# A change to a kernel

A Trainium2 kernel in raw Bass. Each change is traced through the code before it is run; then its result is given, and at the end why.

## The inputs

From the reference program:

~~~python
kernel_name = 'mk_conv_seq_d2_conv_nchw256_r2_6fe9de'
~~~

The reference program's inputs, by name, type and shape:

~~~text
x: float32 [8, 128, 32, 32]
L0_conv_norm_w: float32 [128]
L0_conv_norm_b: float32 [128]
L0_conv_wq: float32 [128, 128]
L0_conv_bq: float32 [128]
L0_conv_wk: float32 [128, 128]
L0_conv_bk: float32 [128]
L0_conv_wv: float32 [128, 128]
L0_conv_bv: float32 [128]
L0_conv_wp: float32 [128, 128]
L0_conv_bp: float32 [128]
L1_conv_w1: float32 [49, 32]
L1_conv_b1: float32 [32]
L1_conv_w2: float32 [32, 3]
L1_conv_b2: float32 [3]
L1_conv_wr: float32 [128, 128]
~~~

## The kernel

This version passes the check below. Parts that the changes do not touch are left out, as marked.

~~~python
from contextlib import ExitStack
import numpy as np
import concourse.bass as bass
from concourse import mybir
F32 = mybir.dt.float32
F32R = mybir.dt.float32r
ALU = mybir.AluOpType
ACT = mybir.ActivationFunctionType
AX = mybir.AxisListType
B, C, SIDE = 8, 128, 32
N = SIDE * SIDE
P = 128
HALF = 512
TILES = N // P
GROUPS = 16
GN_EPS = 1e-6
SCALE = float(C) ** -0.5
TAPS = 7
NK = TAPS * TAPS
KEPS = 1e-8
NZ = 7
CH = 16 * NZ
NF = (NK + 1) // 2
UA = 2 * CH + 2 * NF
UB = 4 * NZ
UR = UA + TILES * UB
UW = TILES * UA + UB
HID = 32
T_U1, T_U2, T_PR, T_EX, T_COS = 0, HALF, 2 * HALF, 2 * HALF + 2 * P, 2 * HALF + 2 * P + 2 * CH
T_END = T_COS + N
K_MID, K_LO, K_ROWS = 32, 64, 96
LO = 64
M_EYE, M_AVG, M_MASK, M_SEL = 0, P, 2 * P, 2 * P + 16
M_XY = M_SEL + K_ROWS
M_ONES = M_XY + 2
M_MEAN = M_ONES + NK
M_SELT = M_MEAN + 1
M_END = M_SELT + K_ROWS
ML_P2, ML_P = 0, 1
ML_ABS, ML_BIG = 3, 5
ML_TINY, ML_RB = 6, 7
ML_S, ML_A = 8, 10
ML_SQ, ML_N2, ML_NR = 12, 14, 15
ML_M, ML_D = 16, 17
ML_GE = 18
ML_SC, ML_SGN = 20, 22
ML_NN, ML_RN = 23, 24
ML_UV = 25
ML_LAM, ML_L2 = 27, 28
ML_E, ML_K, ML_RS = 29, 30, 31
ML_END = 32
GAM = 2 * NZ * CH
def shape_tables():
# ... lines 54 to 81 left out
    for hl in range(4):
        for w in range(SIDE):
            ana[hl * SIDE + w, TILES * UA + hl * NZ:TILES * UA + (hl + 1) * NZ] = z[w]
    syn = np.zeros((P, T_END))
    for w in range(16):
        for q in range(NZ):
            syn[w * NZ + q, T_U1 + w:T_U1 + HALF:16] = -z[:, q]
            syn[w * NZ + q, T_U2 + w * SIDE:T_U2 + (w + 1) * SIDE] = -z[:, q]
    for c in range(2):
        for hl in range(16):
            for a in range(NZ):
                for q in range(NZ):
                    v = z[16 * c + hl, a]
                    syn[hl * NZ + q, T_PR + c * P + a * NZ + q] = v
                    for half in (0, LO):
                        syn[half + a * NZ + q, T_EX + c * CH + hl * NZ + q] = -v
    for third in (0, K_MID, K_LO):
        syn[third:third + NF, T_COS:T_COS + N] = \
            np.stack([np.outer(d[a], d[b]).real.ravel() for a, b in centre])
    g1 = np.stack([np.einsum("rs,w->swr", o[a], d[b]).real.reshape(NZ, -1) for a, b in taps])
# ... lines 102 to 105 left out
    gam = np.zeros((K_ROWS, GAM + NK * NK))
    for third in (0, K_MID, K_LO):
        gam[third:third + NF] = g
    misc = np.zeros((P, M_END))
# ... lines 110 to 113 left out
    for i, (a, b) in enumerate(taps):
        for third in (0, K_MID, K_LO):
            misc[i, M_SEL + third + min(i, NK - 1 - i)] = 1
            t = b * TAPS + a
# ... lines 118 to 124 left out
def attention_filter_kernel(nc, x, norm_w, norm_b, wq, bq, wk, bk, wv, bv, wp, bp, w1, b1, w2, b2,
# ... lines 126 to 128 left out
    with ExitStack() as ctx:
        def sb(name, shape, dt=F32):
            return ctx.enter_context(nc.sbuf_tensor(name, shape, dt))
        def sem(name):
            return ctx.enter_context(nc.semaphore(name))
        X = sb("X", [P, B * N])
        T = sb("T", [P, N])
        HNH, HNL = sb("HNH", [P, N], F32R), sb("HNL", [P, N], F32R)
        QH, QL = sb("QH", [P, N], F32R), sb("QL", [P, N], F32R)
        KH, KL = sb("KH", [P, N], F32R), sb("KL", [P, N], F32R)
        VH, VL = sb("VH", [P, TILES, P], F32R), sb("VL", [P, TILES, P], F32R)
        E = sb("E", [P, 4 * N])
        ETH = sb("ETH", [P, 2 * TILES * HALF], F32R)
        ETL = sb("ETL", [P, 2 * TILES * HALF], F32R)
        XTH, XTL = sb("XTH", [P, TILES, P], F32R), sb("XTL", [P, TILES, P], F32R)
        R = sb("R", [P, B * UR])
        ANH, ANL = sb("ANH", [P, UW], F32R), sb("ANL", [P, UW], F32R)
        SYN = sb("SYN", [P, T_END])
        MISC = sb("MISC", [P, M_END])
        WRAW = E[:, 0:5 * P].rearrange("p (i c) -> p i c", i=5)
        WT = E[:, 5 * P:9 * P].rearrange("p (i c) -> p i c", i=4)
        WPT = E[:, 9 * P:10 * P]
        WH, WL = sb("WH", [P, 4, P], F32R), sb("WL", [P, 4, P], F32R)
        VEC = sb("VEC", [P, 6])
        BQS, BVP = sb("BQS", [P, 1]), sb("BVP", [P, 1])
        STAT = sb("STAT", [P, 12])
        MV = sb("MV", [P, 2])
        GM, GD, GS = sb("GM", [P, 1]), sb("GD", [P, 1]), sb("GS", [P, 1])
        GA, GB = sb("GA", [P, 1]), sb("GB", [P, 1])
        MINUS_HALF, ONE = sb("MINUS_HALF", [P, 1]), sb("ONE", [P, 1])
        UNUSED = sb("UNUSED", [P, 1])
        NMX, RS, RI = sb("NMX", [P, 2]), sb("RS", [P, 4]), sb("RI", [P, 4])
# ... lines 161 to 163 left out
        ML = sb("ML", [NK, ML_END, B])
        FR = R[:, :].rearrange("p (b u) -> p b u", b=B)[:, :, 2 * CH:2 * CH + 2 * NF]
        K = sb("K", [NK, B])
        K3 = sb("K3", [K_ROWS, 2 * B], F32R)
        PS = ctx.enter_context(nc.psum_tensor("PS", [P, 8 * HALF], F32))
        eye = MISC[:, M_EYE:M_EYE + P]
        avg = MISC[:, M_AVG:M_AVG + P]
        QI, KI, VI, RI_ = 0, 1, 2, 3
        def s_bank(t):
            return PS[:, (t % 2) * N:(t % 2 + 1) * N]
        def bank(i, n=HALF, parts=P):
            return PS[0:parts, i * HALF:i * HALF + n]
        ET_BANK, PV_BANK, MISC_BANK = 4, 6, 7
        GN1_AT, GN2_AT, W1S_AT = 256, 288, 320
        LAST_PV_BANK, LAST_U_BANK = 0, 1
        MIX_BANK = (5, 7)
        at = [0]
        def carve(n):
            a = at[0]
            at[0] += n
            return ETH[:, a:a + n], ETL[:, a:a + n]
        SYH, SYL = carve(T_END)
        RTH, RTL = carve(4 * P)
        V3 = carve(P)[0]
        VTH, VTL = carve(4 * P)
        GH, GL = carve(4 * CH)
        ZH, ZL = carve(N)
        KB = carve(P)[0]
# ... lines 192 to 194 left out
        KHAT, KX, ZF, GF = E[:, 0:N], E[:, N:2 * N], E[:, 2 * N:3 * N], E[:, 3 * N:3 * N + 4 * CH]
        RST = T[:, 0:4 * P]
        R3S = T[0:NK, 4 * P:5 * P]
        G3S = T[0:NK, 7 * P:8 * P]
        GC = T[0:CH, 5 * P:5 * P + B * 4 * NZ]
        G3C = E[0:NK, 3 * N + 4 * CH:3 * N + 4 * CH + B * NK]
        names = """
            d_x0 d_xs d_w d_w2 d_vec d_misc d_ana d_syn d_mlp d_gam d_out
            g_one p_wt v_wpt v_wt p_bvp v_bvp v_bqs a_wh v_wl a_ah g_al v_w2r p_w1s v_w1s a_root
            v_st p_gn1 p_gn2 v_gn g_gn v_t a_hh v_hl g_hl
            p_q a_qh v_ql p_k a_kh v_kl p_v a_vh v_vl
            p_s v_mx a_exp v_ri g_scl p_tr a_hi v_lo
            p_pv v_x1 g_x1 p_xt a_xh v_xl p_u a_ur
            v_m2 a_mag p_c25 v_c25 p_hid v_hid p_par v_ml v_n2 a_nr a_lam v_ex a_ex p_sum v_k p_k3 a_k3 v_k3
            g_g3z a_gam g_gam p_g v_g a_sh v_syl
            g_rst p_rt a_rth v_rtl p_r3 a_r3 v_g3s p_v3 a_v3h v_v3l v_gf a_gh v_gl p_vt a_vth v_vtl
            a_kbh p_kh a_kh2 g_kx p_z v_z a_zh g_zl p_o v_o""".split()
        s = {n: sem(n) for n in names}
        block = ctx.enter_context(nc.Block())
        def passes(hi1, lo1, hi2, lo2):
            return ((hi1, hi2), (hi1, lo2), (lo1, hi2))
        def attention(run, eng):
            run(0, True, False, True)
            with eng.Fori(1, B - 1) as b:
                run(b, True, True, True)
            run(B - 1, True, True, False)
            run(B, False, True, False)
        def synthesis(first, step, eng):
            first()
            step(0, 3)
            with eng.Fori(1, B - 3) as i:
                step(i, 3)
            for i in range(B - 3, B):
                step(i, B - 1 - i)
        def is_later(n):
            return not isinstance(n, int) or n > 0
        @block.sync
        def _(sp):
            sp.dma_start(MISC[:], misc).then_inc(s["d_misc"], 16)
            for i, w in ((0, wq), (1, wk), (4, wr)):
                sp.dma_start(WRAW[:, i, :], w).then_inc(s["d_w"], 16)
            sp.wait_ge(s["d_vec"], 16 * 6)
            sp.dma_start(R[:, 0:UW], ana).then_inc(s["d_ana"], 16)
            sp.dma_start(W1[:], w1).then_inc(s["d_mlp"], 16)
            sp.dma_start(B1[:], b1.rearrange("(c a) -> c a", a=1)).then_inc(s["d_mlp"], 16)
            sp.dma_start(W2[:], w2).then_inc(s["d_mlp"], 16)
            sp.dma_start(B2[:], b2.rearrange("(a c) -> a c", a=1).broadcast_to([NK, 3]))\
                .then_inc(s["d_mlp"], 16)
            for b in range(1, B):
                sp.dma_start(X[:, b * N:(b + 1) * N], x_v[b]).then_inc(s["d_xs"], 16)
            sp.dma_start(SYN[:], syn).then_inc(s["d_syn"], 16)
            sp.wait_ge(s["p_tr"], 2 * TILES * B)
            sp.dma_start(E[0:K_ROWS, 0:GAM + NK * NK], gam).then_inc(s["d_gam"], 16)
            with sp.Fori(0, B) as b:
                sp.wait_ge(s["v_o"], 2 * b + 2)
                sp.dma_start(out_v[:, bass.ds(b, 1), :], X[:, bass.ds(b * N, N)])\
                    .then_inc(s["d_out"], 16)
            sp.wait_ge(s["d_out"], 16 * B)
        @block.tensor
        def _(pe):
            def mm(o, a, b_, start, stop):
                return pe.matmul(o, a, b_, start=start, stop=stop)
            pe.wait_ge(s["d_misc"], 16)
            def group_norm_mean(n, bk_):
                pe.wait_ge(s["v_st"], 3 * n + 3)
                mm(bank(bk_)[:, GN1_AT:GN1_AT + 1], avg, MV[:, 0:1], True, True).then_inc(s["p_gn1"], 1)
            def group_norm_variance(n, bk_):
                pe.wait_ge(s["v_gn"], 8 * n + 3)
                mm(bank(bk_)[:, GN2_AT:GN2_AT + 1], avg, GD[:], True, True).then_inc(s["p_gn2"], 1)
            group_norm_mean(0, PV_BANK)
            pe.wait_ge(s["d_w"], 16 * 3)
            pe.wait_ge(s["d_w2"], 16 * 2)
            for slot, i in enumerate((0, 1, 3, 4)):
                ins = pe.transpose(bank(MISC_BANK)[:, slot * P:(slot + 1) * P], WRAW[:, i, :], eye)
            ins.then_inc(s["p_wt"], 1)
            group_norm_variance(0, PV_BANK)
            pe.wait_ge(s["v_wpt"], 1)
            pe.wait_ge(s["v_gn"], 4)
            pe.wait_ge(s["d_vec"], 16 * 6)
            mm(bank(PV_BANK)[:, 0:P], WRAW[:, 2, :], WPT, True, True)
            mm(bank(PV_BANK)[:, P:P + 1], WPT, VEC[:, 4:5], True, True).then_inc(s["p_bvp"], 1)
            def project(w, done, base):
                for h in range(2):
                    o = PS[:, base + h * HALF:base + (h + 1) * HALF]
                    for n, (a, r) in enumerate(passes(WH[:, w, :], WL[:, w, :],
                                                      HNH[:, h * HALF:(h + 1) * HALF],
                                                      HNL[:, h * HALF:(h + 1) * HALF])):
                        ins = mm(o, a, r, n == 0, n == 2)
                    ins.then_inc(s[done], 1)
            def scores(b, t):
                q0 = slice(t * P, (t + 1) * P)
                for n, (a, r) in enumerate(passes(QH[:, q0], QL[:, q0], KH, KL)):
                    for h in range(2):
                        ins = mm(s_bank(t)[:, h * HALF:(h + 1) * HALF], a,
                                 r[:, h * HALF:(h + 1) * HALF], n == 0, n == 2)
                ins.then_inc(s["p_s"], 1)
            def transposes(b, t):
                pe.wait_ge(s["g_scl"], TILES * b + t + 1)
                for k in range(2):
                    if is_later(b) or t > 0:
                        pe.wait_ge(s["v_lo"], 2 * (TILES * b + t) + k - 1)
                    for j in range(4):
                        c0 = (t % 4) * N + (4 * k + j) * P
                        ins = pe.transpose(bank(ET_BANK + k)[:, j * P:(j + 1) * P],
                                           E[:, c0:c0 + P], eye)
                    ins.then_inc(s["p_tr"], 1)
            def values(b, h, c, pv=PV_BANK):
                if c == 0:
                    pe.wait_ge(s["v_lo"], 16 * b + 8 * h + 8)
                    if pv == PV_BANK and (is_later(b) or h > 0):
                        pe.wait_ge(s["v_x1"], 2 * b + h)
                if h == 0 and c == 0:
                    pe.wait_ge(s["v_vl"], 2 * b + 1)
                if h == 0 and c == 2:
                    pe.wait_ge(s["v_vl"], 2 * b + 2)
                for j in (2 * c, 2 * c + 1):
                    e0 = (h * TILES + j) * HALF
                    for n, (a, r) in enumerate(passes(VH[:, j, :], VL[:, j, :],
                                                      ETH[:, e0:e0 + HALF], ETL[:, e0:e0 + HALF])):
                        ins = mm(bank(pv), a, r, j == 0 and n == 0, j == TILES - 1 and n == 2)
                if c == 3:
                    ins.then_inc(s["p_pv"], 1)
            def x1_transposes(p, h):
                pe.wait_ge(s["v_x1"], 2 * p + h + 1)
                for j in range(4):
                    c0 = h * HALF + j * P
                    ins = pe.transpose(bank(MISC_BANK)[:, j * P:(j + 1) * P], T[:, c0:c0 + P], eye)
                ins.then_inc(s["p_xt"], 1)
            def project_v(b, h):
                for j in range(4):
                    t0 = (4 * h + j) * P
                    for n, (a, r) in enumerate(passes(HNH[:, t0:t0 + P], HNL[:, t0:t0 + P],
                                                      WH[:, VI, :], WL[:, VI, :])):
                        ins = mm(bank(MISC_BANK)[:, j * P:(j + 1) * P], a, r, n == 0, n == 2)
                ins.then_inc(s["p_v"], 1)
            def in_tile(t, o):
                rows = slice(TILES * UA, UW)
                for n, (a, r) in enumerate(passes(XTH[:, t, :], XTL[:, t, :],
                                                  ANH[:, rows], ANL[:, rows])):
                    ins = mm(o[:, UA + t * UB:UA + (t + 1) * UB], a, r, n == 0, n == 2)
                return ins
            def over_tiles(t, o):
                cols = slice(t * UA, (t + 1) * UA)
                for n, (a, r) in enumerate(passes(XTH[:, t, :], XTL[:, t, :],
                                                  ANH[:, cols], ANL[:, cols])):
                    mm(o[:, 0:UA], a, r, t == 0 and n == 0, t == TILES - 1 and n == 2)
            def analysis(p):
                pe.wait_ge(s["v_xl"], 2 * p + 2)
                pe.wait_ge(s["g_al"], 1)
                for t in range(TILES // 2):
                    in_tile(t, bank(MISC_BANK))
                for t in range(TILES):
                    over_tiles(t, bank(MISC_BANK))
                for t in range(TILES // 2, TILES):
                    ins = in_tile(t, bank(MISC_BANK))
                ins.then_inc(s["p_u"], 1)
            def rt(n):
                pe.wait_ge(s["g_rst"], 2 * n + 2)
                if is_later(n):
                    pe.wait_ge(s["v_rtl"], n)
                else:
                    pe.wait_ge(s["v_lo"], 2 * TILES * B)
                for i in range(4):
                    ins = pe.transpose(bank(4)[0:CH, i * P:(i + 1) * P],
                                       RST[:, i * CH:(i + 1) * CH], eye)
                ins.then_inc(s["p_rt"], 1)
            def r3(n, after_mix=True):
                pe.wait_ge(s["v_rtl"], n + 1)
                pe.wait_ge(s["v_syl"], 1)
                if after_mix:
                    pe.wait_ge(s["v_o"], 2 * n - 3)
                m = 0
                for c in range(2):
                    w = slice(T_PR + c * P, T_PR + (c + 1) * P)
                    d_ = slice((2 + c) * P, (3 + c) * P)
                    for a, r in passes(SYH[0:CH, w], SYL[0:CH, w], RTH[0:CH, d_], RTL[0:CH, d_]):
                        ins = mm(bank(5)[:, 0:P], a, r, m == 0, m == 5)
                        m += 1
                ins.then_inc(s["p_r3"], 1)
            def v3(n):
                pe.wait_ge(s["a_r3"], n + 1)
                pe.wait_ge(s["v_g3s"], n + 1)
                mm(bank(5)[:, P:2 * P], G3S, R3S, True, True).then_inc(s["p_v3"], 1)
            def vt(n):
                pe.wait_ge(s["v_gl"], n + 1)
                for i in range(4):
                    d_ = slice(i * P, (i + 1) * P)
                    g = slice(i * CH, (i + 1) * CH)
                    jobs = list(passes(GH[0:CH, g], GL[0:CH, g], RTH[0:CH, d_], RTL[0:CH, d_]))
                    if i >= 2:
                        if i == 2:
                            pe.wait_ge(s["v_v3l"], n + 1)
                        w = slice(T_EX + (i - 2) * CH, T_EX + (i - 1) * CH)
                        jobs += [(SYH[:, w], V3), (SYL[0:NK, w], V3[0:NK, :])]
                    for m, (a, r) in enumerate(jobs):
                        ins = mm(bank(6)[0:CH, d_], a, r, m == 0, m == len(jobs) - 1)
                ins.then_inc(s["p_vt"], 1)
            def khat(n, h):
                if h == 0:
                    pe.wait_ge(s["v_syl"], 2)
                    pe.wait_ge(s["a_kbh"], n + 1)
                if is_later(n):
                    pe.wait_ge(s["a_kh2"], 2 * n + h - 1)
                w = slice(T_COS + h * HALF, T_COS + (h + 1) * HALF)
                mm(bank(2 + h), KB[0:K_ROWS, :], SYH[0:K_ROWS, w], True, True)\
                    .then_inc(s["p_kh"], 1)
            def z(b, h):
                pe.wait_ge(s["v_vtl"], b + 1)
                jobs = []
                d_ = slice((2 + h) * P, (3 + h) * P)
                for a, r in passes(VTH[0:CH, d_], VTL[0:CH, d_], SYH[0:CH, T_U2:T_U2 + HALF],
                                   SYL[0:CH, T_U2:T_U2 + HALF]):
                    jobs.append((bank(h), a, r))
                w = slice(T_U1 + h * 256, T_U1 + (h + 1) * 256)
                grid = bank(h).rearrange("c (h w) -> c h w", w=SIDE)
                for i in range(2):
                    d_ = slice(i * P, (i + 1) * P)
                    for a, r in passes(VTH[0:CH, d_], VTL[0:CH, d_], SYH[0:CH, w], SYL[0:CH, w]):
                        jobs.append((grid[:, :, 16 * i:16 * (i + 1)], a,
                                     r.rearrange("c (h w) -> c h w", w=16)))
                for m, (o, a, r) in enumerate(jobs):
                    ins = mm(o, a, r, m == 0, m == len(jobs) - 1)
                ins.then_inc(s["p_z"], 1)
            def mix(b, h):
                pe.wait_ge(s["g_zl"], 2 * b + h + 1)
                if is_later(b):
                    pe.wait_ge(s["v_o"], 2 * b + h - 1)
                d_ = slice(h * HALF, (h + 1) * HALF)
                for m, (a, r) in enumerate(passes(WH[:, RI_, :], WL[:, RI_, :], ZH[:, d_], ZL[:, d_])):
                    ins = mm(bank(MIX_BANK[h]), a, r, m == 0, m == 2)
                ins.then_inc(s["p_o"], 1)
            def image(b, cur, prev, nxt):
                p = b - 1
                if prev:
                    transposes(p, 6)
                if cur:
                    if prev:
                        pe.wait_ge(s["v_hl"], 2)
                        pe.wait_ge(s["g_hl"], b)
                        pe.wait_ge(s["a_exp"], TILES * b - 1)
                    else:
                        pe.wait_ge(s["v_wl"], 1)
                        pe.wait_ge(s["v_hl"], 1)
                    project(QI, "p_q", 0)
                    if prev:
                        pe.wait_ge(s["a_exp"], TILES * b)
                    project(KI, "p_k", N)
                for t in range(TILES):
                    if cur:
                        if t == 0:
                            if prev:
                                values(p, 0, 2)
                            else:
                                project_v(0, 0)
                            pe.wait_ge(s["v_kl"], 2 * b + 2)
                        if t >= 2:
                            pe.wait_ge(s["a_exp"], TILES * b + t - 1)
                        scores(b, t)
                        if t >= 2:
                            transposes(b, t - 2)
                        if nxt and t == 4:
                            group_norm_variance(b + 1, MISC_BANK)
                    if prev:
                        if t == 0 and not cur:
                            values(p, 0, 2)
                        if t == 1:
                            transposes(p, 7)
                            values(p, 0, 3)
                        pv = PV_BANK if cur else LAST_PV_BANK
                        if t == 2:
                            values(p, 1, 0, pv=pv)
                            pe.wait_ge(s["a_ur"], b)
                            x1_transposes(p, 0)
                        if t == 3:
                            values(p, 1, 1, pv=pv)
                            if nxt:
                                pe.wait_ge(s["v_xl"], 2 * p + 1)
                                group_norm_mean(b + 1, MISC_BANK)
                        if t == 4:
                            values(p, 1, 2, pv=pv)
                        if t == 5:
                            if not cur:
                                rt(0)
                            values(p, 1, 3, pv=pv)
                    if cur:
                        if not prev and t == 1:
                            pe.wait_ge(s["v_vl"], 1)
                            project_v(0, 1)
                        if not prev and t == 3:
                            pe.wait_ge(s["v_vl"], 2)
                            group_norm_mean(1, MISC_BANK)
                        if prev and t == 4:
                            if nxt:
                                pe.wait_ge(s["v_gn"], 8 * b + 12)
                            else:
                                pe.wait_ge(s["v_xl"], 2 * p + 1)
                            project_v(b, 0)
                        if prev and t == 5:
                            pe.wait_ge(s["v_vl"], 2 * b + 1)
                            project_v(b, 1)
                    if t == 6 and not cur:
                        o = bank(LAST_U_BANK)
                        pe.wait_ge(s["v_xl"], 2 * p + 1)
                        for k in range(TILES // 2):
                            in_tile(k, o)
                        x1_transposes(p, 1)
                        for k in range(TILES):
                            if k == TILES // 2:
                                pe.wait_ge(s["v_xl"], 2 * p + 2)
                            over_tiles(k, o)
                        for k in range(TILES // 2, TILES):
                            ins = in_tile(k, o)
                        ins.then_inc(s["p_u"], 1)
                        r3(0, False)
                    if t == 6 and cur:
                        if prev:
                            pe.wait_ge(s["v_vl"], 2 * b + 2)
                            x1_transposes(p, 1)
                        else:
                            pe.wait_ge(s["d_mlp"], 16 * 4)
                            mm(bank(PV_BANK)[0:NF, W1S_AT:W1S_AT + HID],
                               MISC[0:NK, M_SEL:M_SEL + NF], W1[:], True, True)\
                                .then_inc(s["p_w1s"], 1)
                            pe.wait_ge(s["v_w1s"], 1)
                        values(b, 0, 0)
                    if t == 7 and cur:
                        if prev:
                            analysis(p)
                        values(b, 0, 1)
            attention(image, pe)
            A, D = bank(6), bank(7)
            pe.wait_ge(s["a_mag"], 1)
            for b in range(B):
                ins = mm(A[0:NF, b:b + 1], R[:, b * UR + 2 * CH + NF:b * UR + UA],
                         MISC[:, M_MEAN:M_MEAN + 1], True, True)
            ins.then_inc(s["p_c25"], 1)
            pe.wait_ge(s["v_c25"], 1)
            mm(D[0:HID, 0:B], W1S[:], C25[:], True, True).then_inc(s["p_hid"], 1)
            pe.wait_ge(s["v_hid"], 1)
            pe.wait_ge(s["v_w2r"], 1)
            for j in range(3):
                ins = mm(A[0:NK, 32 + j * B:32 + (j + 1) * B], W2R[:, j, :], HIDV[:], True, True)
            ins.then_inc(s["p_par"], 1)
            def kernel_and_borders():
                pe.wait_ge(s["a_ex"], 1)
                mm(A[0:NK, 64:64 + B], MISC[0:NK, M_ONES:M_ONES + NK], ML[:, ML_K, :], True, True)\
                    .then_inc(s["p_sum"], 1)
                pe.wait_ge(s["v_k"], 1)
                for g, w in enumerate((M_SEL, M_SELT)):
                    ins = mm(A[0:K_ROWS, 96 + g * B:96 + (g + 1) * B], MISC[0:NK, w:w + K_ROWS],
                             K[:], True, True)
                ins.then_inc(s["p_k3"], 1)
                pe.wait_ge(s["v_k3"], 1)
                pe.wait_ge(s["a_r3"], 1)
                pe.wait_ge(s["g_gam"], 1)
                for i in range(2 * NZ):
                    ins = mm(bank(5)[0:CH, i * 2 * B:(i + 1) * 2 * B],
                             GAMR[:, i * CH:(i + 1) * CH], K3[:], True, True)
                ins.then_inc(s["p_g"], 1)
                pe.wait_ge(s["g_gam"], 2)
                for i in range(NK):
                    ins = mm(bank(4)[0:NK, i * B:(i + 1) * B], GAM3R[:, i * NK:(i + 1) * NK],
                             K3[:, 0:B], True, True)
                ins.then_inc(s["p_g"], 1)
            def first():
                kernel_and_borders()
                khat(0, 0)
                khat(0, 1)
                pe.wait_ge(s["v_g"], 3)
                v3(0)
                vt(0)
                rt(1)
# ... lines 567 to 582 left out
        def _(act):
# ... lines 584 to 594 left out
            def hn_hi(b):
                act.wait_ge(s["v_t"], b + 1)
                act.activation(HNH[:], T[:], ACT.Copy).then_inc(s["a_hh"], 1)
# ... lines 598 to 601 left out
            def project_hi(dst, base, bias, done, out_sem, b):
                for h in range(2):
                    act.wait_ge(s[done], 2 * b + h + 1)
                    act.activation(dst[:, h * HALF:(h + 1) * HALF],
                                   PS[:, base + h * HALF:base + (h + 1) * HALF], ACT.Identity,
                                   bias=bias).then_inc(s[out_sem], 1)
            def exp(b, t):
                act.wait_ge(s["v_mx"], TILES * b + t + 1)
                act.activation(E[:, (t % 4) * N:(t % 4 + 1) * N], s_bank(t), ACT.Exp,
                               bias=NMX[:, t % 2:t % 2 + 1],
                               accum_out=RS[:, t % 4:t % 4 + 1]).then_inc(s["a_exp"], 1)
            def et_hi(b, t):
                h, i = t // 4, t % 4
                et = ETH[:, :].rearrange("p (h j n) -> p h j n", h=2, j=TILES)
                for k in range(2):
                    act.wait_ge(s["p_tr"], 2 * (TILES * b + t) + k + 1)
                    act.activation(et[:, h, 4 * k:4 * k + 4, i * P:(i + 1) * P],
                                   bank(ET_BANK + k).rearrange("p (j n) -> p j n", j=4),
                                   ACT.Copy).then_inc(s["a_hi"], 1)
            def misc_hi(dst, done, n, out_sem):
                act.wait_ge(s[done], n)
                act.activation(dst, bank(MISC_BANK).rearrange("p (j n) -> p j n", j=4), ACT.Copy)\
                    .then_inc(s[out_sem], 1)
            def k_hi(n):
                if is_later(n):
                    act.wait_ge(s["p_kh"], 2 * n)
                else:
                    act.wait_ge(s["v_k3"], 1)
                act.activation(KB[0:K_ROWS, :], K3[:, bass.ds(n, 1)].bitcast(F32)
                               .broadcast_to([K_ROWS, P]), ACT.Copy).then_inc(s["a_kbh"], 1)
            def g_hi(n):
                act.wait_ge(s["v_gf"], n + 1)
                if is_later(n):
                    act.wait_ge(s["p_vt"], n)
                act.activation(GH[0:CH, :], GF[0:CH, :], ACT.Copy).then_inc(s["a_gh"], 1)
            def khat_copy(n, h):
                act.wait_ge(s["p_kh"], 2 * n + h + 1)
                if is_later(n):
                    act.wait_ge(s["g_kx"], 2 * n + h - 1)
                act.activation(KHAT[:, h * HALF:(h + 1) * HALF], bank(2 + h), ACT.Copy)\
                    .then_inc(s["a_kh2"], 1)
            def copy(dst, src, done, n, out_sem):
                act.wait_ge(s[done], n)
                act.activation(dst, src, ACT.Copy).then_inc(s[out_sem], 1)
            def z_hi(b, h):
                d_ = slice(h * HALF, (h + 1) * HALF)
                copy(ZH[:, d_], ZF[:, d_], "v_z", 2 * b + h + 1, "a_zh")
            def rt_hi(n):
                copy(RTH[0:CH, :], bank(4, HALF, CH), "p_rt", n + 1, "a_rth")
            def r3_copy(n):
                copy(R3S, bank(5, P, NK), "p_r3", n + 1, "a_r3")
            def v3_hi(n):
                copy(V3, bank(5)[:, P:2 * P], "p_v3", n + 1, "a_v3h")
            def vt_hi(n):
                copy(VTH[0:CH, :], bank(6, HALF, CH), "p_vt", n + 1, "a_vth")
            def image(b, cur, prev, nxt):
# ... lines 658 to 661 left out
                if cur:
                    if not prev:
                        act.wait_ge(s["v_bqs"], 1)
                    project_hi(QH, 0, BQS[:, 0:1], "p_q", "a_qh", b)
                    project_hi(KH, N, VEC[:, 3:4], "p_k", "a_kh", b)
                for t in range(TILES):
                    if prev and t == 0:
# ... lines 669 to 679 left out
                    if prev:
                        if t == 2 and not cur:
                            act.wait_ge(s["d_syn"], 16)
                            act.wait_ge(s["p_pv"], 2 * p + 1)
                            act.activation(SYH, SYN[:], ACT.Copy).then_inc(s["a_sh"], 1)
                        if t == 5 and not cur:
                            rt_hi(0)
# ... lines 687 to 710 left out
            def roots():
                act.wait_ge(s["v_n2"], 1)
                act.activation(ML[:, ML_NR, :], ML[:, ML_N2, :], ACT.Sqrt).then_inc(s["a_nr"], 1)
                act.activation(ML[:, ML_LAM, :], ML[:, ML_P2, :], ACT.Exp).then_inc(s["a_lam"], 1)
                act.activation(GAM3R, GAM3S, ACT.Copy).then_inc(s["a_gam"], 1)
# ... lines 716 to 750 left out
        def _(dve):
            TT, TS, STT = dve.tensor_tensor, dve.tensor_scalar, dve.scalar_tensor_tensor
            def stats(n):
                for h in range(2):
                    dve.bn_stats(STAT[:, 6 * h:6 * h + 6], X[:, bass.ds(n * N + h * HALF, HALF)])\
                        .then_inc(s["v_st"], 1)
                dve.wait_ge(s["v_st"], 3 * n + 2)
            def stats_end():
                dve.bn_aggr(MV[:], STAT[:]).then_inc(s["v_st"], 1)
            def group_norm_a(n, bk_):
                dve.wait_ge(s["p_gn1"], n + 1)
                TT(GM[:], bank(bk_)[:, GN1_AT:GN1_AT + 1], MV[:, 0:1], ALU.subtract).then_inc(s["v_gn"], 1)
                dve.wait_ge(s["v_gn"], 8 * n + 1)
                TT(GS[:], GM[:], GM[:], ALU.mult).then_inc(s["v_gn"], 1)
                dve.wait_ge(s["v_gn"], 8 * n + 2)
                TT(GD[:], GS[:], MV[:, 1:2], ALU.add).then_inc(s["v_gn"], 1)
            def group_norm_b(n, bk_):
                dve.wait_ge(s["p_gn2"], n + 1)
                TS(GS[:], bank(bk_)[:, GN2_AT:GN2_AT + 1], GN_EPS, None, ALU.add).then_inc(s["v_gn"], 1)
            def group_norm_c(n):
                dve.wait_ge(s["g_gn"], n + 1)
                TS(GA[:], GD[:], VEC[:, 0:1], None, ALU.mult).then_inc(s["v_gn"], 1)
                TT(GS[:], GM[:], MV[:, 0:1], ALU.add).then_inc(s["v_gn"], 1)
                dve.wait_ge(s["v_gn"], 8 * n + 6)
                TT(GS[:], GS[:], GA[:], ALU.mult).then_inc(s["v_gn"], 1)
                dve.wait_ge(s["v_gn"], 8 * n + 7)
                TS(GB[:], GS[:], -1.0, VEC[:, 1:2], ALU.mult, ALU.add).then_inc(s["v_gn"], 1)
                dve.wait_ge(s["v_gn"], 8 * n + 8)
# ... lines 779 to 795 left out
            def hn(b):
                TS(T[:], X[:, bass.ds(b * N, N)], GA[:], GB[:],
                   ALU.mult, ALU.add).then_inc(s["v_t"], 1)
            hn(0)
            dve.wait_ge(s["a_wh"], 1)
            TT(WL[:], WT, WH[:].bitcast(F32), ALU.subtract).then_inc(s["v_wl"], 1)
            def hn_lo(b):
                dve.wait_ge(s["a_hh"], b + 1)
                TT(HNL[:], T[:], HNH[:].bitcast(F32), ALU.subtract).then_inc(s["v_hl"], 1)
            hn_lo(0)
            dve.wait_ge(s["v_bvp"], 1)
            def project_lo(dst, hi, base, bias, done, out_sem, b):
                for h in range(2):
                    d_ = slice(h * HALF, (h + 1) * HALF)
                    dve.wait_ge(s[done], 2 * b + h + 1)
                    STT(out=dst[:, d_], in0=PS[:, base + h * HALF:base + (h + 1) * HALF],
                        scalar=bias, in1=hi[:, d_].bitcast(F32), op0=ALU.add, op1=ALU.subtract)\
                        .then_inc(s[out_sem], 1)
            def row_max(b, t):
                dve.wait_ge(s["p_s"], TILES * b + t + 1)
                dve.tensor_reduce(NMX[:, t % 2:t % 2 + 1], s_bank(t), AX.X, ALU.max, negate=True)\
                    .then_inc(s["v_mx"], 1)
            def row_sum(b, t):
                dve.wait_ge(s["a_exp"], TILES * b + t + 1)
                dve.reciprocal(RI[:, t % 4:t % 4 + 1], RS[:, t % 4:t % 4 + 1])\
                    .then_inc(s["v_ri"], 1)
            def et_lo(b, t):
                h, i = t // 4, t % 4
                etl, eth = (e[:, :].rearrange("p (h j n) -> p h j n", h=2, j=TILES)
                            for e in (ETL, ETH))
                for k in range(2):
                    dve.wait_ge(s["a_hi"], 2 * (TILES * b + t) + k + 1)
                    part = (slice(None), h, slice(4 * k, 4 * k + 4), slice(i * P, (i + 1) * P))
                    TT(etl[part], bank(ET_BANK + k).rearrange("p (j n) -> p j n", j=4),
                       eth[part].bitcast(F32), ALU.subtract).then_inc(s["v_lo"], 1)
            def misc_lo(lo, hi, done, n, out_sem):
                dve.wait_ge(s[done], n)
                TT(lo, bank(MISC_BANK).rearrange("p (j n) -> p j n", j=4), hi.bitcast(F32),
                   ALU.subtract).then_inc(s[out_sem], 1)
            def residual(p, h, pv=PV_BANK):
                dve.wait_ge(s["p_pv"], 2 * p + h + 1)
                STT(out=T[:, h * HALF:(h + 1) * HALF], in0=bank(pv), scalar=BVP[:, 0:1],
                    in1=X[:, bass.ds(p * N + h * HALF, HALF)], op0=ALU.add, op1=ALU.add)\
                    .then_inc(s["v_x1"], 1)
            def lo(dst, full, hi, done, n, out_sem):
                dve.wait_ge(s[done], n)
                TT(dst, full, hi.bitcast(F32), ALU.subtract).then_inc(s[out_sem], 1)
            def g_full(n):
                if is_later(n):
                    dve.wait_ge(s["v_gl"], n)
                gc = GC[:, bass.ds(n * 4 * NZ, 4 * NZ)]
                TT(GF[0:CH, :].rearrange("p (c w q) -> p c w q", c=4, w=16),
                   gc.rearrange("p (c a q) -> p c a q", c=4, a=1).broadcast_to([CH, 4, 16, NZ]),
                   MISC[0:CH, M_MASK:M_MASK + 16].rearrange("p (c w q) -> p c w q", c=1, q=1)
                   .broadcast_to([CH, 4, 16, NZ]), ALU.mult).then_inc(s["v_gf"], 1)
            def g3_copy(n):
                if is_later(n):
                    dve.wait_ge(s["p_v3"], n)
                dve.tensor_copy(G3S.rearrange("p (s c) -> p s c", s=2)[:, :, 0:NK],
                                G3C[:, bass.ds(n * NK, NK)].rearrange("p (s c) -> p s c", s=1)
                                .broadcast_to([NK, 2, NK])).then_inc(s["v_g3s"], 1)
            def g_lo(n):
                dve.wait_ge(s["v_gf"], n + 1)
                lo(GL[0:CH, :], GF[0:CH, :], GH[0:CH, :], "a_gh", n + 1, "v_gl")
            def rt_lo(n):
                lo(RTL[0:CH, :], bank(4, HALF, CH), RTH[0:CH, :], "a_rth", n + 1, "v_rtl")
            def v3_lo(n):
                lo(V3[LO:P, :], bank(5)[LO:P, P:2 * P], V3[LO:P, :], "a_v3h", n + 1, "v_v3l")
            def vt_lo(n):
                lo(VTL[0:CH, :], bank(6, HALF, CH), VTH[0:CH, :], "a_vth", n + 1, "v_vtl")
            def z_sum(b, h):
                d_ = slice(h * HALF, (h + 1) * HALF)
                dve.wait_ge(s["p_z"], 2 * b + h + 1)
                dve.wait_ge(s["g_kx"], 2 * b + h + 1)
                if is_later(b):
                    dve.wait_ge(s["g_zl"], 2 * b + h - 1)
                TT(ZF[:, d_], bank(h), KX[:, d_], ALU.add).then_inc(s["v_z"], 1)
            def result(b, h):
                dve.wait_ge(s["p_o"], 2 * b + h + 1)
                xs = X[:, bass.ds(b * N + h * HALF, HALF)]
                TT(xs, bank(MIX_BANK[h]), xs, ALU.add).then_inc(s["v_o"], 1)
            def image(b, cur, prev, nxt):
                p = b - 1
                if cur:
                    project_lo(QL, QH, 0, BQS[:, 0:1], "a_qh", "v_ql", b)
                    project_lo(KL, KH, N, VEC[:, 3:4], "a_kh", "v_kl", b)
                for t in range(TILES):
                    if prev and t == 0:
                        et_lo(p, 6)
                    if nxt and t == 4:
                        group_norm_a(b + 1, MISC_BANK)
                    if not prev and t == 0:
                        misc_lo(VL[:, 0:4, :], VH[:, 0:4, :], "a_vh", 1, "v_vl")
                    if cur:
                        row_max(b, t)
                    if nxt and t == 4:
                        group_norm_b(b + 1, MISC_BANK)
                    if prev and t == 1:
                        et_lo(p, 7)
                    if cur and t >= 2:
                        et_lo(b, t - 2)
                    if cur:
                        if nxt and prev and t == TILES - 1:
                            dve.wait_ge(s["g_x1"], 2 * p + 2)
                            dve.wait_ge(s["p_xt"], 2 * p + 2)
                            hn(b + 1)
                        if not prev and t == TILES - 2:
                            hn_lo(1)
                        if nxt and t == 2:
                            dve.wait_ge(s["d_xs"], 16 * (B - 1))
                            stats(b + 1)
                        if prev and t == 1:
                            residual(p, 0)
                        row_sum(b, t)
                        if nxt:
                            if t == 2:
                                stats_end()
                            if t == 5:
                                group_norm_c(b + 1)
                                if not prev:
                                    hn(1)
                    if prev:
                        if t == 1 and not cur:
                            residual(p, 0)
                            if True:
                                dve.wait_ge(s["a_sh"], 1)
                                TT(SYL[:, 0:T_COS], SYN[:, 0:T_COS],
                                   SYH[:, 0:T_COS].bitcast(F32), ALU.subtract)\
                                    .then_inc(s["v_syl"], 1)
                                mid = SYH[K_MID:K_LO, T_COS:T_END]
                                TT(mid, SYN[K_MID:K_LO, T_COS:T_END], mid.bitcast(F32),
                                   ALU.subtract).then_inc(s["v_syl"], 1)
                        if t == 2:
                            misc_lo(XTL[:, 0:4, :], XTH[:, 0:4, :], "a_xh", 2 * p + 1, "v_xl")
                        if t == 5:
                            if not cur:
                                rt_lo(0)
                            residual(p, 1, PV_BANK if cur else LAST_PV_BANK)
                    if cur:
                        if prev and t == 4:
                            misc_lo(VL[:, 0:4, :], VH[:, 0:4, :], "a_vh", 2 * b + 1, "v_vl")
                        if t == (5 if prev else 1):
                            misc_lo(VL[:, 4:8, :], VH[:, 4:8, :], "a_vh", 2 * b + 2, "v_vl")
                        if t == 5 and not prev:
                            dve.wait_ge(s["d_mlp"], 16 * 4)
                            dve.tensor_copy(W2R[:], W2[:, :].rearrange("p (j a) -> p j a", a=1)
                                            .broadcast_to([HID, 3, NK])).then_inc(s["v_w2r"], 1)
                            dve.wait_ge(s["p_w1s"], 1)
                            dve.tensor_copy(W1S[:], bank(PV_BANK)[0:NF, W1S_AT:W1S_AT + HID])\
                                    .then_inc(s["v_w1s"], 1)
                    if prev and t == 6:
                        misc_lo(XTL[:, 4:8, :], XTH[:, 4:8, :], "a_xh", 2 * p + 2, "v_xl")
            attention(image, dve)
            A, D = bank(6), bank(7)
            dve.wait_ge(s["a_ur"], B + 1)
            TT(FR, FR, FR, ALU.mult).then_inc(s["v_m2"], 1)
            dve.wait_ge(s["v_m2"], 1)
            TT(FR[:, :, 0:NF], FR[:, :, 0:NF], FR[:, :, NF:2 * NF], ALU.add)\
                .then_inc(s["v_m2"], 1)
            dve.wait_ge(s["p_c25"], 1)
            dve.tensor_copy(C25[:], A[0:NF, 0:B]).then_inc(s["v_c25"], 1)
            dve.wait_ge(s["p_hid"], 1)
            TS(HIDV[:], D[0:HID, 0:B], B1[:, 0:1], 0.0, ALU.add, ALU.max).then_inc(s["v_hid"], 1)
            ml = [0]
            def small(ins):
                ml[0] += 1
                ins.then_inc(s["v_ml"], 1)
            def settle():
                dve.wait_ge(s["v_ml"], ml[0])
            def m(i, n=1):
                return ML[:, i:i + n, :]
            def wide(i, n):
                return m(i).broadcast_to([NK, n, B])
            def params():
                dve.wait_ge(s["p_par"], 1)
                for j, row in enumerate((ML_P, ML_P + 1, ML_P2)):
                    small(TS(ML[:, row, :], A[0:NK, 32 + j * B:32 + (j + 1) * B], B2[:, j:j + 1],
                             None, ALU.add))
                settle()
            def mlp_kernel():
                small(STT(out=m(ML_ABS, 2), in0=m(ML_P, 2), scalar=-1.0, in1=m(ML_P, 2),
                          op0=ALU.mult, op1=ALU.max))
                settle()
                small(TT(m(ML_BIG), m(ML_ABS), m(ML_ABS + 1), ALU.max))
                settle()
                small(TS(m(ML_TINY), m(ML_BIG), 1e-36, None, ALU.is_lt))
                small(TS(m(ML_RB), m(ML_BIG), 1e-36, None, ALU.max))
                settle()
                small(dve.reciprocal(m(ML_RB), m(ML_RB)))
                settle()
                small(TT(m(ML_S, 4), m(ML_P, 4), wide(ML_RB, 4), ALU.mult))
                settle()
                p1 = ML[:, ML_S + 1:ML_S + 4:2, :]
                small(TT(p1, p1, wide(ML_TINY, 2), ALU.add))
                settle()
                small(TT(m(ML_SQ, 2), m(ML_S, 2), m(ML_S, 2), ALU.mult))
                settle()
                TT(m(ML_N2), m(ML_SQ), m(ML_SQ + 1), ALU.add).then_inc(s["v_n2"], 1)
                small(TS(m(ML_GE), m(ML_S + 1), 0.0, None, ALU.is_lt))
                small(TS(m(ML_GE + 1), m(ML_S + 1), 0.0, None, ALU.is_ge))
                small(TS(m(ML_SGN), m(ML_S), 0.0, None, ALU.is_ge))
                settle()
                small(TS(m(ML_SGN), m(ML_SGN), 2.0, -1.0, ALU.mult, ALU.add))
                dve.wait_ge(s["a_nr"], 1)
                small(TT(m(ML_M), m(ML_A + 1), m(ML_NR), ALU.add))
                settle()
                small(TT(m(ML_D), m(ML_M), m(ML_A), ALU.subtract))
                small(TT(m(ML_NN), m(ML_M), m(ML_M), ALU.mult))
                settle()
# ... lines 1005 to 1017 left out
                small(STT(out=m(ML_UV), in0=m(ML_SC + 1), scalar=y_, in1=m(ML_UV), op0=ALU.mult,
                          op1=ALU.subtract))
                small(STT(out=m(ML_UV + 1), in0=m(ML_SC), scalar=y_, in1=m(ML_UV + 1),
                          op0=ALU.mult, op1=ALU.add))
# ... lines 1022 to 1038 left out
                TT(K[:], ML[:, ML_K, :], ML[:, ML_RS, :], ALU.mult).then_inc(s["v_k"], 1)
                lo(K3[K_LO:K_ROWS, :], A[K_LO:K_ROWS, 96:96 + 2 * B], K3[K_LO:K_ROWS, :],
                   "a_k3", 1, "v_k3")
            def g_columns():
                dve.wait_ge(s["p_g"], 1)
                for g in range(2):
                    dve.tensor_copy(GC.rearrange("p (b c) -> p c b", b=B)
                                    [:, g * 2 * NZ:(g + 1) * 2 * NZ, :],
                                    bank(5)[0:CH, 0:4 * NZ * B]
                                    .rearrange("p (c b) -> p c b", b=2 * B)
                                    [:, :, g * B:(g + 1) * B]).then_inc(s["v_g"], 1)
                dve.wait_ge(s["v_g"], 2)
                dve.wait_ge(s["g_gam"], 2)
            def g3_columns():
                dve.wait_ge(s["p_g"], 2)
                dve.tensor_copy(G3C.rearrange("p (b c) -> p c b", b=B),
                                bank(4)[0:NK, 0:NK * B].rearrange("p (c b) -> p c b", b=B))\
                    .then_inc(s["v_g"], 1)
                dve.wait_ge(s["v_g"], 3)
                dve.wait_ge(s["g_g3z"], 1)
# ... lines 1059 to 1089 left out
        def _(pool):
            TT = pool.tensor_tensor
# ... lines 1092 to 1095 left out
            def rstd(n):
                pool.wait_ge(s["v_gn"], 8 * n + 4)
                TT(GD[:], GS[:], MINUS_HALF[:], ALU.pow).then_inc(s["g_gn"], 1)
            def hn_lo(b):
                pool.wait_ge(s["a_hh"], b + 1)
                TT(HNL[:], T[:], HNH[:].bitcast(F32), ALU.subtract).then_inc(s["g_hl"], 1)
            rstd(0)
            pool.wait_ge(s["a_ah"], 1)
            TT(ANL[:], R[:, 0:UW], ANH[:].bitcast(F32), ALU.subtract).then_inc(s["g_al"], 1)
            def scale(b, t):
                pool.wait_ge(s["v_ri"], TILES * b + t + 1)
                e = E[:, (t % 4) * N:(t % 4 + 1) * N]
                TT(e, e, RI[:, t % 4:t % 4 + 1].broadcast_to([P, N]), ALU.mult)\
                    .then_inc(s["g_scl"], 1)
            def keep_x1(p, h):
                pool.wait_ge(s["v_x1"], 2 * p + h + 1)
                pool.tensor_copy(X[:, bass.ds(p * N + h * HALF, HALF)],
                                 T[:, h * HALF:(h + 1) * HALF]).then_inc(s["g_x1"], 1)
            def rst(n):
                if is_later(n):
                    pool.wait_ge(s["p_rt"], n)
                else:
                    pool.wait_ge(s["p_xt"], 2 * B - 1)
                    pool.wait_ge(s["g_x1"], 2 * B - 1)
                pool.tensor_copy(RST[:, 0:2 * CH], R[:, bass.ds(n * UR, 2 * CH)])\
                    .then_inc(s["g_rst"], 1)
                pool.tensor_copy(RST[:, 2 * CH:4 * CH], R[:, bass.ds(n * UR + UA, 2 * CH)])\
                    .then_inc(s["g_rst"], 1)
            def k_x1(n, h):
                d_ = slice(h * HALF, (h + 1) * HALF)
                pool.wait_ge(s["a_kh2"], 2 * n + h + 1)
                if is_later(n):
                    pool.wait_ge(s["v_z"], 2 * n + h - 1)
                TT(KX[:, d_], KHAT[:, d_], X[:, bass.ds(n * N + h * HALF, HALF)], ALU.mult)\
                    .then_inc(s["g_kx"], 1)
            def z_lo(b, h):
                d_ = slice(h * HALF, (h + 1) * HALF)
                pool.wait_ge(s["a_zh"], 2 * b + h + 1)
                TT(ZL[:, d_], ZF[:, d_], ZH[:, d_].bitcast(F32), ALU.subtract)\
                    .then_inc(s["g_zl"], 1)
            def image(b, cur, prev, nxt):
# ... lines 1137 to 1154 left out
            for n, (full, part) in enumerate(((GAMS, GAMR), (GAM3S, GAM3R))):
# ... lines 1156 to 1158 left out
                else:
                    pool.wait_ge(s["g_gam"], n)
                mid = part[K_MID:K_LO, :]
                TT(mid, full[K_MID:K_LO, :], mid.bitcast(F32), ALU.subtract)\
                    .then_inc(s["g_gam"], 1)
            pool.wait_ge(s["g_gam"], 2)
            def first():
                rst(1)
                k_x1(0, 0)
                k_x1(0, 1)
                rst(2)
            def step(i, more):
                z_lo(i, 0)
                z_lo(i, 1)
                if more:
                    k_x1(i + 1, 0)
                    k_x1(i + 1, 1)
                if more > 2:
                    rst(i + 3)
            synthesis(first, step, pool)
_ORDER = ["x", "L0_conv_norm_w", "L0_conv_norm_b", "L0_conv_wq", "L0_conv_bq", "L0_conv_wk",
          "L0_conv_bk", "L0_conv_wv", "L0_conv_bv", "L0_conv_wp", "L0_conv_bp", "L1_conv_w1",
          "L1_conv_b1", "L1_conv_w2", "L1_conv_b2", "L1_conv_wr"]
def kernel(**inputs):
# ... lines 1183 to 1188 left out
    for name, a in named:
        arrays[f"in_{name}"] = a
        args.append(nc.dram_tensor(f"in_{name}", a.shape, mybir.dt.from_np(a.dtype),
                                   kind="ExternalInput").ap())
    out = nc.dram_tensor("out_0", (B, C, SIDE, SIDE), F32, kind="ExternalOutput").ap()
# ... lines 1194 to 1197 left out
~~~

## The check

Each version is built for the chip and then run in the instruction-level simulator with its race detector on. The run must end, and the outputs must be finite and agree with the reference within bounds. A version can fail by a data race, a semaphore race, a deadlock, NaN or inf, wrong values, a read of memory that it has not written, or a refusal by the build. The simulator fills memory that was never written with NaN and refuses most reads of bytes that still belong to an earlier tile.

## Change 1, to the kernel above

~~~diff
--- before.py
+++ after.py
@@ -284,6 +284,11 @@
             def scores(b, t):
                 q0 = slice(t * P, (t + 1) * P)
                 for n, (a, r) in enumerate(passes(QH[:, q0], QL[:, q0], KH, KL)):
+                    if t == 0 and n == 0:
+                        pe.wait_ge(s["v_ql"], 2 * b + 2)
+                        pe.wait_ge(s["a_kh"], 2 * b + 2)
+                    if t == 0 and n == 1:
+                        pe.wait_ge(s["v_kl"], 2 * b + 2)
                     for h in range(2):
                         ins = mm(s_bank(t)[:, h * HALF:(h + 1) * HALF], a,
                                  r[:, h * HALF:(h + 1) * HALF], n == 0, n == 2)
@@ -446,7 +451,6 @@
                                 values(p, 0, 2)
                             else:
                                 project_v(0, 0)
-                            pe.wait_ge(s["v_kl"], 2 * b + 2)
                         if t >= 2:
                             pe.wait_ge(s["a_exp"], TILES * b + t - 1)
                         scores(b, t)
@@ -917,14 +921,13 @@
                     if prev:
                         if t == 1 and not cur:
                             residual(p, 0)
-                            if True:
-                                dve.wait_ge(s["a_sh"], 1)
-                                TT(SYL[:, 0:T_COS], SYN[:, 0:T_COS],
-                                   SYH[:, 0:T_COS].bitcast(F32), ALU.subtract)\
-                                    .then_inc(s["v_syl"], 1)
-                                mid = SYH[K_MID:K_LO, T_COS:T_END]
-                                TT(mid, SYN[K_MID:K_LO, T_COS:T_END], mid.bitcast(F32),
-                                   ALU.subtract).then_inc(s["v_syl"], 1)
+                            dve.wait_ge(s["a_sh"], 1)
+                            TT(SYL[:, 0:T_COS], SYN[:, 0:T_COS],
+                               SYH[:, 0:T_COS].bitcast(F32), ALU.subtract)\
+                                .then_inc(s["v_syl"], 1)
+                            mid = SYH[K_MID:K_LO, T_COS:T_END]
+                            TT(mid, SYN[K_MID:K_LO, T_COS:T_END], mid.bitcast(F32),
+                               ALU.subtract).then_inc(s["v_syl"], 1)
                         if t == 2:
                             misc_lo(XTL[:, 0:4, :], XTH[:, 0:4, :], "a_xh", 2 * p + 1, "v_xl")
                         if t == 5:
~~~

### Trace

1. The diff, hunk by hunk.
   - `scores` gains, at `t == 0 and n == 0`, waits on `v_ql` and `a_kh` at `2 * b + 2`, and at `t == 0 and n == 1` a wait on `v_kl` at `2 * b + 2`. Buffers: QH, QL, KH, KL. PSUM: banks 0 and 1 (`s_bank(0)`).
   - The PE `image` loses `pe.wait_ge(s["v_kl"], 2 * b + 2)`, which stood at t = 0 ahead of `scores(b, t)`.
   - The vector `image` loses `if True:` and dedents the SYL and `mid` subtractions by one level.

2. What moves on the PE queue. `passes(QH[:, q0], QL[:, q0], KH, KL)` yields (QH, KH), (QH, KL), (QL, KH) for n = 0, 1, 2. The old wait was followed at once by `scores(b, 0)`, since the `a_exp` wait between them needs `t >= 2`. So exactly two matmuls, n = 0 with h = 0 and 1, can now run before `v_kl` reaches 2b+2. Everything later on PE still stands behind that wait.

3. Are the operands of n = 0 complete? It reads QH columns 0:128 and all 1024 columns of KH. KH is written by `project_hi(KH, N, VEC[:, 3:4], "p_k", "a_kh", b)`, one increment per half. At b = 0 the count is 2 after both halves; at b = 3 it is 8; at b = 7 it is 16. The wait asks for 2, 8 and 16, so both halves of KH have landed.
   QH has no direct wait on PE. The vector engine's `project_lo` waits `a_qh` at `2 * b + h + 1` before each QL half and increments `v_ql` when that half completes. `v_ql` at 2b+2 therefore needs `a_qh` at 2b+2, which closes QH through the chain ScalarE, VectorE, PE.

4. Are banks 0 and 1 free when n = 0 writes with `start` true? `project(QI, "p_q", 0)` left Q there. Its readers are `project_hi(QH, 0, ...)`, done by `a_qh` 2b+2, and the two STT instructions of `project_lo(QL, QH, 0, ...)`, done by `v_ql` 2b+2. Both halves are needed, because h = 1 of the matmul overwrites bank 1; the count 2b+2 includes both increments. Earlier readers, `exp(p, 6)` and `row_max(p, 6)`, were drained before `project(QI)` by `a_exp` at `TILES * b - 1`, with `row_max` ahead of that exp through `v_mx`. The start is safe.

5. Can n = 0 collide with the KL subtraction that may still be running? `project_lo(KL, KH, N, ...)` reads PS columns 1024:2048, which are banks 2 and 3. The matmuls write columns 0:1024, banks 0 and 1. The Trainium skill's PSUM page makes a collision a matter of the same bank and quadrant, so different banks run side by side. SBUF is only read in common: KH is an input both to the matmul and to the subtraction, and nothing writes it in that window.

6. The second and third passes. n = 1 reads KL. DVE increments `v_kl` twice per image, and the wait asks for 2 at b = 0, 8 at b = 3, 16 at b = 7, so both halves exist. n = 2 reads QL, covered by `v_ql` 2b+2 already met at n = 0.
   A pause between n = 0 and n = 1 leaves two accumulation groups open, one in bank 0 and one in bank 1. Does another `first_mm` fall into either bank during the pause? PE is itself stopped, and no other engine changes those bits. The sums continue intact.

7. Does `scores(b, 1)` lose its guard? It writes `s_bank(1)`, banks 2 and 3, which held K. It carries no wait of its own for t = 1, as before. Its matmuls follow the `v_kl` wait in PE order: that wait is met only after both KL reads are complete, and KH's reads are complete by `a_kh`. Overwriting K in PSUM stays ordered.

8. Could the new waits hang? For image b, PE has issued both projections, hence `p_q` and `p_k`, before `scores`. ScalarE runs `project_hi` for QH and KH at the head of `image`, and VectorE runs QL then KL at its head; neither waits on `p_s` of this image there. Lines 658 to 661 of the ScalarE `image` are left out, but the old wait already required `a_kh` 2b+2, because `project_lo` waits on it before each KL half. The new waits ask for nothing the old one did not imply. For b = 8, `cur` is false and `scores` is not called.

9. Could a semaphore be met by a different increment, for instance one of the next image? `v_ql` 2b+3 needs `a_qh` 2b+3, which needs `p_q` 2b+3 from `project` of image b+1, issued after these scores on PE. The same holds for `a_kh` through `p_k` and for `v_kl` through `a_kh`. Each semaphore is raised by one engine and never cleared, so the counts match one to one. In the loop, `b` is the same loop value already used in `2 * b + 2`.

10. The overwrite of Q and K by image b+1 also depends on those same `p_q` and `p_k` increments. The Trainium skill says matmuls start and complete in program order, so scores of image b have finished reading by then.

11. The vector hunk. `if True:` always ran its body. The dedented lines sit level with `residual(p, 0)`, still under `if t == 1 and not cur`. The `a_sh` wait, both `v_syl` increments and the operands are the same, so `v_syl` still reaches 1 and 2.

12. Weighing. The riskiest new access is the n = 0 matmul pair writing banks 0 and 1 before `v_kl`. It is closed by `pe.wait_ge(s["v_ql"], 2 * b + 2)` for the banks and QH, and by the `a_kh` wait for KH. No fault remains, and the forecast is a pass.

Verdict before the run: it passes the check (chance of passing: 96 in 100).

### Result

The version passed the check.

## Why change 1 passed

A near version failed with a data race:

~~~text
PsumBankConflict: PSUM bank conflict (core 0): PE WRITE(PS) and the earlier DVE READ(PS) both use PSUM bank 0, partitions 0-31, and nothing orders them: the earlier instruction is DVE instruction #22 and engine PE is only synchronized with DVE instructions through #21.
[cut]
~~~

From that version to this one:

~~~diff
--- before.py
+++ after.py
@@ -286,4 +286,5 @@
                 for n, (a, r) in enumerate(passes(QH[:, q0], QL[:, q0], KH, KL)):
                     if t == 0 and n == 0:
+                        pe.wait_ge(s["v_ql"], 2 * b + 2)
                         pe.wait_ge(s["a_kh"], 2 * b + 2)
                     if t == 0 and n == 1:
~~~

The place that could break is bank 0 at `scores(b, 0)`. `project(QI, "p_q", 0)` leaves Q in banks 0 and 1. ScalarE reads it for QH, and VectorE reads it again in `project_lo(QL, QH, 0, ...)`. The first pass of `scores` overwrites those banks. Before the change, the `v_kl` wait stood ahead of it, and VectorE issues both QL instructions before the KL ones in its FIFO queue, so the QL reads were covered. The change delays the `v_kl` wait to `n == 1`, so the two n = 0 matmuls need their own guard: `pe.wait_ge(s["v_ql"], 2 * b + 2)`, met only when both QL halves have completed.

The near version lacked just that line. There `a_kh` at 2b+2 proves that ScalarE has finished QH and KH, but says nothing of VectorE's QL reads. The near version's message names a PE write and an earlier DVE read in PSUM bank 0, with PE synchronized only through DVE instruction #21 and the read being #22. That read is likely the first QL half, at b = 0; the message does not name the source line. The Trainium skill's PSUM page gives the rule: two engines on one bank and quadrant must be ordered. The simulator pass shows nothing about the chip.

The trace in hindsight. The forecast was right. Step 4 decided it: it names both readers of banks 0 and 1 and shows that `v_ql` at 2b+2 includes both QL halves. The counts 2, 8 and 16 for b = 0, 3 and 7 recount correctly, as does `TILES * b - 1` for `exp(p, 6)`. Step 8 touches left-out ScalarE lines 658 to 661 and says so; its claim that nothing there waits on `p_s` was not visible, but the old `v_kl` wait already needed the same `a_kh` count. The passing run settles that doubt about a hang.

To carry over. When a wait is moved later among matmuls, check for the ones now ahead of it every engine that still reads the PSUM banks they overwrite, not only who produces their operands: here a ScalarE semaphore did not cover the VectorE reader.
